# A change to a kernel

A Trainium2 kernel in Tile for eight cores. Each change is traced through the code before it is run; then its result is given, and at the end why.

## The inputs

From the reference program:

~~~python
kernel_name = 'mk_adj_preln_d1_adj_r2_1bc152'
_drawn_inputs = setup_float32
def setup_float32(seed: int=0):
    np.random.seed(seed)
    _w = jnp.asarray
    def _rec_inputs():
        import jax
        import jax.numpy as jnp
        _gk = jax.random.key(0)
        x = -0.0002928 + 1 * jax.random.normal(jax.random.fold_in(_gk, 1), (4096, 256), jnp.float32)
        _w = (1.0 + jnp.arange(4096, dtype=jnp.float32)) ** (-0.5)
        _w = _w / _w.mean()
        _pij = jnp.clip(0.00195312 * _w[:, None] * _w[None, :], 0.0, 1.0)
        _a = jax.random.uniform(jax.random.fold_in(_gk, 2), (4096, 4096)) < _pij
        _a = jnp.logical_or(_a, jnp.swapaxes(_a, -1, -2))
        _a = jnp.logical_or(_a, jnp.eye(4096, dtype=bool))
        _af = _a.astype(jnp.float32)
        _af = _af * jax.random.uniform(jax.random.fold_in(_gk, 3), (4096, 4096), jnp.float32, 0.05, 5.41998)
        adj = _af
        return (x, adj)
    x, adj = _rec_inputs()
    def _L0_gnn_setup():
        import jax, jax.numpy as jnp
        import numpy as np
        N = 4096
        D = 256
        key = jax.random.key(0)
        ks = jax.random.split(key, 6)
        s = 1.0 / np.sqrt(D)
        return {'x': jax.random.normal(ks[0], (N, D), jnp.float32), 'spatial_encoding': jax.random.normal(ks[1], (N, N), jnp.float32), 'edge_encoding': jax.random.normal(ks[2], (N, N), jnp.float32), 'Wq': jax.random.normal(ks[3], (D, D), jnp.float32) * s, 'bq': jnp.zeros((D,), jnp.float32), 'Wk': jax.random.normal(ks[4], (D, D), jnp.float32) * s, 'bk': jnp.zeros((D,), jnp.float32), 'Wv': jax.random.normal(ks[5], (D, D), jnp.float32) * s, 'bv': jnp.zeros((D,), jnp.float32)}
    _L0_gnn_all = _L0_gnn_setup()
    _L0_gnn_in = {k: v for k, v in _L0_gnn_all.items() if k in ('Wq', 'bq', 'Wk', 'bk', 'Wv', 'bv')}
    del _L0_gnn_all
    return {'x': x, 'adj': adj, 'L0_gnn_Wq': _L0_gnn_in['Wq'], 'L0_gnn_bq': _L0_gnn_in['bq'], 'L0_gnn_Wk': _L0_gnn_in['Wk'], 'L0_gnn_bk': _L0_gnn_in['bk'], 'L0_gnn_Wv': _L0_gnn_in['Wv'], 'L0_gnn_bv': _L0_gnn_in['bv']}
def setup_float32(seed=0):
    import zlib
    import numpy as np
    out = dict(_drawn_inputs(seed))
    spreads = {'L0_gnn_bq': (0.0, 0.71), 'L0_gnn_bk': (0.0, 0.8), 'L0_gnn_bv': (0.0, 0.1)}
    factors = {}
    for name, (base, spread) in spreads.items():
        noise = np.random.default_rng([zlib.crc32(name.encode()), seed]).standard_normal(out[name].shape)
        drawn = base * np.exp(spread * noise) if base else spread * noise
        out[name] = jnp.asarray(drawn.astype(out[name].dtype))
    for name, factor in factors.items():
        out[name] = (out[name] * factor).astype(out[name].dtype)
    return out
def setup_inputs():
    return {k: jnp.asarray(v).astype(jnp.bfloat16) for k, v in setup_float32(0).items()}
~~~

## The kernel

This version passes the check below.

~~~python
import concourse.bass as bass
from concourse import mybir
from concourse.masks import make_identity
F32 = mybir.dt.float32
BF16 = mybir.dt.bfloat16
U32 = mybir.dt.uint32
ALU = mybir.AluOpType
ACTF = mybir.ActivationFunctionType
AX = mybir.AxisListType
ENG = mybir.EngineType
GROUPS = [list(range(8))]
def input_shard_spec():
    return {}
def kernel(tc, ins, outs):
    nc = tc.nc
    x, adj = ins["x"], ins["adj"]
    Wq, bq, Wk = ins["L0_gnn_Wq"], ins["L0_gnn_bq"], ins["L0_gnn_Wk"]
    Wv, bv = ins["L0_gnn_Wv"], ins["L0_gnn_bv"]
    out = outs[0]
    pid_sp = nc.sync.partition_id()
    def after(one, other):
        tc.add_manual_dep(
            one.ins, other.ins.name,
            mybir.DependencyInfo(mybir.DependencyClass.Sync, mybir.DependencyReason.DATA), reason="dma order",
        )
    with (
        tc.tile_pool(name="const", bufs=1) as cp,
        tc.tile_pool(name="work", bufs=3) as wp,
        tc.tile_pool(name="psS", bufs=3, space=bass.MemoryType.PSUM) as psS,
        tc.tile_pool(name="psO", bufs=1, space=bass.MemoryType.PSUM) as psO,
        tc.tile_pool(name="psM", bufs=1, space=bass.MemoryType.PSUM) as psM,
        tc.manual_schedule(engines={ENG.PE, ENG.Activation, ENG.DVE, ENG.SP}),
    ):
        def big(name):
            return psS.tile([128, 1024], F32, name=name, tag="s")
        def small(name, shape=(128, 4), dt=F32):
            return psM.tile(list(shape), dt, name=name, tag="m")
        wq_sb = cp.tile([128, 2, 256], BF16, name="wq_sb")
        wk_sb = cp.tile([128, 2, 256], BF16, name="wk_sb")
        nc.scalar.dma_start(out=wq_sb[:], in_=Wq[:, :].rearrange("(h p) d -> p h d", p=128))
        nc.scalar.dma_start(out=wk_sb[:], in_=Wk[:, :].rearrange("(h p) d -> p h d", p=128))
        pid_act = nc.scalar.partition_id()
        xq = cp.tile([128, 2, 2, 256], BF16, name="xq")
        xv = x[:, :].rearrange("(a r b i p) d -> b a i r (p d)", a=4, r=8, b=2, i=32, p=2)
        for b in range(2):
            eng, pid = (nc.sync, pid_sp) if b == 0 else (nc.scalar, pid_act)
            eng.dma_start(
                out=xq[:, b].rearrange("q p d -> q (p d)"),
                in_=xv[b][:, :, bass.ds(pid, 1), :].rearrange("a i r e -> a i (r e)"),
            )
        adj_sb = [cp.tile([128, 4, 1024], BF16, name=f"adj{m}") for m in range(4)]
        av = adj[:, :].rearrange("(m r t j) (a k) -> m t a j r k", m=4, r=8, t=4, j=32, a=4)
        def load_adj(m, t, eng=nc.sync, pid=pid_sp):
            return eng.dma_start(
                out=adj_sb[m][:, t, :],
                in_=av[m, t][:, :, bass.ds(pid, 1), :].rearrange("a j r k -> a j (r k)"),
            )
        wv_sb = cp.tile([128, 2, 256], BF16, name="wv_sb")
        brow = cp.tile([1, 256], BF16, name="brow")
        bvb = cp.tile([128, 256], BF16, name="bvb")
        bvb3 = cp.tile([128, 128], BF16, name="bvb3")
        for t in range(3):
            load_adj(0, t)
        nc.gpsimd.dma_start(out=wv_sb[:], in_=Wv[:, :].rearrange("(h p) d -> p h d", p=128))
        nc.gpsimd.dma_start(out=brow[:], in_=bq[:].rearrange("(o d) -> o d", o=1))
        load_adj(0, 3, nc.gpsimd, nc.gpsimd.partition_id())
        eps = cp.tile([128, 1], F32, name="eps")
        nc.vector.memset(eps[:], 1e-5)
        ones = cp.tile([1, 8], BF16, name="ones")
        nc.vector.memset(ones[:], 1.0)
        junk = cp.tile([128, 2], F32, name="junk")
        nc.scalar.activation(out=junk[:, 0:1], in_=eps[:], func=ACTF.Abs_reciprocal_sqrt)
        zeros = cp.tile([128, 512], BF16, name="zeros")
        nc.vector.memset(zeros[:], 0.0)
        warm = psO.tile([128, 512], F32, name="warm", tag="O")
        def keep_busy(n, cols=512):
            for _ in range(n):
                nc.tensor.matmul(warm[:, 0:cols], lhsT=zeros[:, 0:128], rhs=zeros[:, 0:cols], start=True, stop=True)
        keep_busy(9)
        mr = cp.tile([128, 32], BF16, name="mr")
        nc.gpsimd.memset(mr[:], 0.0)
        ident = cp.tile([128, 128], BF16, name="ident")
        make_identity(nc, ident[:])
        m2i = cp.tile([128, 4], BF16, name="m2i")
        nc.gpsimd.tensor_scalar(out=m2i[:], in0=ident[:, 0:4], scalar1=-2.0, scalar2=None, op0=ALU.mult)
        V_own = cp.tile([128, 4, 2, 129], BF16, name="V_own")
        nc.gpsimd.memset(V_own[:, :, :, 128:129], 1.0)
        def unit(m, h):
            return 2 * max(m - 1, 0) + h
        xr = cp.tile([128, 256], BF16, name="xr")
        xr3 = cp.tile([128, 6, 128], BF16, name="xr3")
        hT_own = cp.tile([128, 2, 2, 128, 2], BF16, name="hT_own")
        sts, mvs, rss, hns = [], [], [], []
        for b in range(2):
            sts.append(wp.tile([128, 2, 6], F32, name="st", tag="st", bufs=2))
            mvs.append(wp.tile([128, 2, 2], F32, name="mv", tag="mv", bufs=2))
            rss.append(wp.tile([128, 2], F32, name="rs", tag="rs", bufs=2))
            hns.append(wp.tile([128, 2, 256], BF16, name="hn", tag="hn", bufs=2))
        def ln_stats(b, p):
            nc.vector.bn_stats(out=sts[b][:, p, :], in_=xq[:, b, p, :])
        def ln_std(b):
            for p in range(2):
                nc.vector.bn_aggr(out=mvs[b][:, p, :], in_=sts[b][:, p, :])
            nc.scalar.activation(
                out=rss[b][:], in_=mvs[b][:, :, 1], func=ACTF.Abs_reciprocal_sqrt, bias=eps[:], scale=1.0
            )
        def ln_scale(b):
            for p in range(2):
                nc.vector.tensor_scalar(
                    out=hns[b][:, p, :], in0=xq[:, b, p, :], scalar1=mvs[b][:, p, 0:1], scalar2=rss[b][:, p : p + 1],
                    op0=ALU.subtract, op1=ALU.mult,
                )
        def ln_flip(b, p):
            hps = psS.tile([128, 2, 128], BF16, name="hps", tag="s")
            for dh in range(2):
                nc.tensor.transpose(hps[:, dh, :], hns[b][:, p, 128 * dh : 128 * dh + 128], ident[:])
            return nc.scalar.activation(out=hT_own[:, b, :, :, p], in_=hps[:], func=ACTF.Relu)
        bqc = cp.tile([128, 2], BF16, name="bqc")
        bp = cp.tile([128, 2], F32, name="bp")
        ln_stats(0, 0)
        ln_stats(0, 1)
        ln_std(0)
        ln_scale(0)
        ln_stats(1, 0)
        ln_stats(1, 1)
        ln_flip(0, 0)
        ln_flip(0, 1)
        ln_std(1)
        ln_scale(1)
        A = cp.tile([128, 2, 256], BF16, name="A")
        aps = big("aps")
        for mh in range(2):
            for kh in range(2):
                nc.tensor.matmul(
                    aps[:, 256 * mh : 256 * mh + 256], lhsT=wq_sb[:, kh, 128 * mh : 128 * mh + 128],
                    rhs=wk_sb[:, kh, :], start=(kh == 0), stop=(kh == 1),
                )
        bps = small("bps")
        for h in range(2):
            nc.tensor.matmul(
                bps[:, h : h + 1], lhsT=brow[:, 128 * h : 128 * h + 128], rhs=ones[:, 0:1], start=True, stop=True
            )
        nc.scalar.copy(out=A[:].rearrange("d h e -> d (h e)"), in_=aps[:, 0:512])
        keep_busy(3)
        ln_flip(1, 0)
        last_relu = ln_flip(1, 1)
        wvT = cp.tile([128, 2, 256], BF16, name="wvT")
        wps = psS.tile([128, 2, 256], BF16, name="wps", tag="s")
        for vh in range(2):
            for dh in range(2):
                nc.tensor.transpose(
                    wps[:, dh, 128 * vh : 128 * vh + 128], wv_sb[:, vh, 128 * dh : 128 * dh + 128], ident[:]
                )
        nc.scalar.copy(out=wvT[:], in_=wps[:])
        nc.scalar.activation(out=junk[:, 1:2], in_=rss[1][:, 0:1], func=ACTF.Exp)
        nc.vector.tensor_copy(out=bqc[:], in_=bps[:, 0:2])
        bps2 = small("bps2")
        for eh in range(2):
            for kh in range(2):
                nc.tensor.matmul(
                    bps2[:, eh : eh + 1], lhsT=wk_sb[:, kh, 128 * eh : 128 * eh + 128], rhs=bqc[:, kh : kh + 1],
                    start=(kh == 0), stop=(kh == 1),
                )
        nc.vector.tensor_copy(out=bp[:], in_=bps2[:, 0:2])
        qp = cp.tile([128, 2, 2, 128, 2], BF16, name="qp")
        def q_proj(b):
            qps = big("qps")
            for eh in range(2):
                for dh in range(2):
                    nc.tensor.matmul(
                        qps[:, 256 * eh : 256 * eh + 256], lhsT=A[:, dh, 128 * eh : 128 * eh + 128],
                        rhs=hT_own[:, b, dh].rearrange("d c p -> d (c p)"), start=(dh == 0), stop=(dh == 1),
                    )
            for eh in range(2):
                nc.vector.tensor_scalar(
                    out=qp[:, eh, b].rearrange("e c p -> e (c p)"), in0=qps[:, 256 * eh : 256 * eh + 256],
                    scalar1=bp[:, eh : eh + 1], scalar2=1.0 / 32.0, op0=ALU.add, op1=ALU.mult,
                )
        q_proj(0)
        q_proj(1)
        vps = big("vps")
        for b in range(2):
            for p in range(2):
                for dh in range(2):
                    nc.tensor.matmul(
                        vps[:, 512 * b + 256 * p : 512 * b + 256 * p + 256], lhsT=hT_own[:, b, dh, :, p],
                        rhs=wvT[:, dh, :], start=(dh == 0), stop=(dh == 1),
                    )
        nc.scalar.copy(out=V_own[:, :, :, 0:128], in_=vps[:].rearrange("q (m c v) -> q m c v", m=4, c=2))
        hT = cp.tile([128, 8, 2, 2, 4, 64], BF16, name="hT")
        V = cp.tile([128, 8, 4, 2, 129], BF16, name="V")
        xb = cp.tile([128, 256], F32, name="xb")
        xb3 = cp.tile([128, 6, 128], F32, name="xb3")
        Stile, mxs, Sbs, Ps, PTs, Os = {}, {}, {}, {}, {}, {}
        mps, nps, nm = {}, {}, {}
        def open_group(m):
            if m not in mxs:
                mxs[m] = wp.tile([128, 3, 4], BF16, name="mx", tag="mx", bufs=4)
        def open_sb(m, t):
            if (m, t) not in Sbs:
                Sbs[m, t] = wp.tile([128, 1024], F32, name="sb", tag="sb", bufs=9)
        def qk_bank(m, t, S, rhs, dhs=range(2)):
            c0 = 32 * m + 16 * (t % 2)
            for dh in dhs:
                for a in range(4):
                    nc.tensor.matmul(
                        S[32 * a : 32 * a + 32, :],
                        lhsT=qp[:, dh, t // 2, c0 : c0 + 16, :].rearrange("e c p -> e (c p)"), rhs=rhs(dh, a),
                        start=(dh == 0), stop=(dh == 1), tile_position=(0, 32 * a),
                    )
        pairs = [[(2, 0)], [(3, 0)], [(0, 1), (1, 1)], [(2, 1)], [(3, 1)]]
        banks = {}
        def half_bank(t, b):
            if (t, b) not in banks:
                pair = [p for p in pairs if (t, b) in p]
                if pair:
                    S = big("S2")
                    for i, key in enumerate(pair[0]):
                        banks[key] = S[:, 512 * i : 512 * i + 512]
                elif t == 0:
                    banks[t, b] = psO.tile([128, 512], F32, name="S0", tag="O")[:]
                else:
                    banks[t, b] = small("S1", (128, 512))[:]
            return banks[t, b]
        def qk_half(m, t, b, dhs=range(2)):
            qk_bank(m, t, half_bank(t, b), lambda dh, a: hT[:, :, b, dh, a, :], dhs)
        def add_half(m, t, b):
            open_group(m)
            open_sb(m, t)
            return nc.vector.tensor_tensor_reduce(
                out=Sbs[m, t][:].rearrange("q (r b c) -> q r b c", r=8, b=2)[:, :, b, :],
                in0=banks[t, b].rearrange("q (r c) -> q r c", r=8),
                in1=adj_sb[m][:, t, :].rearrange("q (r b c) -> q r b c", r=8, b=2)[:, :, b, :],
                scale=1.0, scalar=-3.0e38, op0=ALU.add, op1=ALU.max, accum_out=mxs[m][:, 1 + b, t : t + 1],
            )
        def join_halves(m, t0, t1):
            return nc.vector.tensor_tensor(
                out=mxs[m][:, 0, t0:t1], in0=mxs[m][:, 1, t0:t1], in1=mxs[m][:, 2, t0:t1], op=ALU.max
            )
        def qk(m, t):
            Stile[m, t] = big("S")
            for h in range(2):
                qk_bank(
                    m, t, Stile[m, t][:, 512 * h : 512 * h + 512], lambda dh, a: hT[:, 4 * h : 4 * h + 4, :, dh, a, :]
                )
        def add(m, t):
            open_group(m)
            open_sb(m, t)
            nc.vector.tensor_tensor_reduce(
                out=Sbs[m, t][:], in0=Stile[m, t][:], in1=adj_sb[m][:, t, :],
                scale=1.0, scalar=-3.0e38, op0=ALU.add, op1=ALU.max, accum_out=mxs[m][:, 0, t : t + 1],
            )
        def mx_flip(m, t0, t1):
            mps[m, t0] = small("mps", (4, 128))
            nc.tensor.matmul(
                mps[m, t0][0 : t1 - t0], lhsT=mxs[m][:, 0, t0:t1], rhs=ident[:], start=True, stop=True,
                tile_position=(0, 0),
            )
        def mx_fold(m, t0, t1):
            n = t1 - t0
            nc.vector.tensor_reduce(
                out=mr[0:n], in_=mps[m, t0][0:n].rearrange("t (a j) -> t j a", a=4), axis=AX.X, op=ALU.max
            )
        def mx_back(m, t0, t1):
            n = t1 - t0
            nps[m, t0] = small("nps")
            for a in range(4):
                nc.tensor.matmul(
                    nps[m, t0][32 * a : 32 * a + 32, 0:n], lhsT=mr[:], rhs=m2i[:, 0:n],
                    start=True, stop=True, tile_position=(0, 32 * a),
                )
        def mx_out(m, t0, t1):
            nm[m] = nm.get(m) or wp.tile([128, 4], F32, name="nm", tag="nm", bufs=4)
            nc.scalar.copy(out=nm[m][:, t0:t1], in_=nps[m, t0][:, 0 : t1 - t0])
        def expo(m, t):
            Ps[m, t] = wp.tile([128, 1024], BF16, name="P", tag="P", bufs=6)
            nc.scalar.activation(
                out=Ps[m, t][:], in_=Sbs[m, t][:], func=ACTF.Exp, bias=nm[m][:, t : t + 1], scale=2.0
            )
        def flip(m, t):
            if m not in PTs:
                PTs[m] = cp.tile([128, 16, 4, 32], U32, name=f"PT{m}")
            nc.vector.transpose(
                out=PTs[m][:, :, t, :], in_=Ps[m, t][:].bitcast(U32).rearrange("q (b i) -> q b i", i=32)
            )
        def values(m, ks):
            PTb = PTs[m][:].bitcast(BF16).rearrange("k b t (j p) -> k b t j p", p=2)
            if m not in Os:
                Os[m] = psO.tile([128, 2, 129], F32, name="O", tag="O")
            for k in ks:
                b, r, p = k // 16, (k // 2) % 8, k % 2
                for t in range(4):
                    nc.tensor.matmul(
                        Os[m][32 * t : 32 * t + 32].rearrange("q c v -> q (c v)"), lhsT=PTb[:, 2 * r + b, t, :, p],
                        rhs=V[:, r, 2 * b + p].rearrange("k c v -> k (c v)"),
                        start=(k == 0), stop=(k == 31), tile_position=(0, 32 * t),
                    )
        def values_half(m, h, ks):
            PTb = PTs[m][:].bitcast(BF16).rearrange("k b t (j p) -> k b (t j) p", p=2)
            if (m, h) not in Os:
                pool, tag = (psO, "O") if m == 0 or (m, h) == (2, 0) else (psS, "s")
                Os[m, h] = pool.tile([128, 129], F32, name="Oh", tag=tag)
            for k in ks:
                b, r, p = k // 16, (k // 2) % 8, k % 2
                for c in range(2):
                    nc.tensor.matmul(
                        Os[m, h][64 * c : 64 * c + 64, :], lhsT=PTb[:, 2 * r + b, 64 * h : 64 * h + 64, p],
                        rhs=V[:, r, 2 * b + p, c, :], start=(k == 0), stop=(k == 31), tile_position=(0, 64 * c),
                    )
        every = cp.tile([128, 8, 256], BF16, name="every")
        ob = cp.tile([128, 256], BF16, name="ob")
        ri = cp.tile([128, 7], F32, name="ri")
        every3 = cp.tile([64, 6, 8, 256], BF16, name="every3")
        ob3 = cp.tile([128, 6, 128], BF16, name="ob3")
        def recip(m):
            nc.vector.reciprocal(out=ri[:, 6:7], in_=Os[m][:, 0, 128:129])
        def norm(m):
            ot = wp.tile([128, 256], F32, name="ot", tag="ot", bufs=2)
            nc.scalar.activation(
                out=ot[:].rearrange("q (c v) -> q c v", c=2), in_=Os[m][:, :, 0:128], func=ACTF.Copy, scale=ri[:, 6:7]
            )
            nc.gpsimd.tensor_tensor(out=ob[:], in0=ot[:], in1=xb[:], op=ALU.add)
        def recip_half(m, h):
            u = unit(m, h)
            nc.vector.reciprocal(out=ri[:, u : u + 1], in_=Os[m, h][:, 128:129])
        def norm_half_act(m, h):
            u = unit(m, h)
            ot = wp.tile([128, 128], F32, name="oth", tag="oth", bufs=2)
            nc.scalar.activation(out=ot[:], in_=Os[m, h][:, 0:128], func=ACTF.Copy, scale=ri[:, u : u + 1])
            nc.gpsimd.tensor_tensor(out=ob3[:, u, :], in0=ot[:], in1=xb3[:, u, :], op=ALU.add)
        def norm_half(m, h):
            u = unit(m, h)
            recip_half(m, h)
            return nc.vector.scalar_tensor_tensor(
                out=ob3[:, u, :], in0=Os[m, h][:, 0:128], scalar=ri[:, u : u + 1], in1=xb3[:, u, :],
                op0=ALU.mult, op1=ALU.add,
            )
        with tc.collective(replica_groups=GROUPS, shared_outs=[hT[:], V[:]], sems=5) as cc:
            s = cc.sems
            n, trig = [], []
            for k, (b, d0, d1) in enumerate([(0, 0, 2), (1, 0, 1), (1, 1, 2)]):
                n.append(cc.remote_dma_broadcast_einops(
                    hT[:, :, b, d0:d1].rearrange("d r h a c -> d r (h a c)"),
                    hT_own[:, b, d0:d1].rearrange("d h c p -> d (h c p)"),
                    remote_sem=s[k], repeat="R p f -> S p R f",
                ))
                trig.append(cc.last_trigger)
                cc.wait_inc(s[k], n[k], acquire=[hT[:, :, b, d0:d1]])
            for t in range(4):
                load_adj(1, t) if t else after(load_adj(1, t), last_relu)
            qk_half(0, 0, 0)
            qk_half(0, 2, 0)
            add_half(0, 0, 0)
            qk_half(0, 1, 0)
            v_gate = add_half(0, 2, 0)
            for b in range(2):
                n.append(cc.remote_dma_broadcast_einops(
                    V[:, :, 2 * b : 2 * b + 2].rearrange("d r m c v -> d r (m c v)"),
                    V_own[:, 2 * b : 2 * b + 2].rearrange("d m c v -> d (m c v)"),
                    remote_sem=s[3 + b], repeat="R p f -> S p R f",
                ))
                trig.append(cc.last_trigger)
                after(trig[-1], v_gate)
            qk_half(0, 3, 0)
            add_half(0, 1, 0)
            qk_half(0, 3, 1, [0])
            qk_half(0, 0, 1, [0])
            add_half(0, 3, 0)
            qk_half(0, 1, 1, [0])
            qk_half(0, 3, 1, [1])
            qk_half(0, 1, 1, [1])
            add_half(0, 3, 1)
            qk_half(0, 0, 1, [1])
            qk_half(0, 2, 1, [0])
            qk_half(0, 2, 1, [1])
            add_half(0, 1, 1)
            qk(1, 2)
            add_half(0, 0, 1)
            add_half(0, 2, 1)
            qk(1, 1)
            adj_gate = join_halves(0, 0, 4)
            after(load_adj(2, 0), adj_gate)
            for t in range(1, 4):
                load_adj(2, t)
            nc.sync.dma_start(
                out=xr[:],
                in_=x[1024:2048, :].rearrange("(r q) d -> q r d", r=8)[:, bass.ds(pid_sp, 1), :].rearrange(
                    "q r d -> q (r d)"
                ),
            )
            nc.sync.dma_start(out=bvb[:], in_=bv[:].rearrange("(o d) -> o d", o=1).to_broadcast([128, 256]))
            for t in range(4):
                load_adj(3, t)
            for m in (0, 2, 3):
                for c in range(2):
                    nc.sync.dma_start(
                        out=xr3[64 * c : 64 * c + 64, unit(m, 0) : unit(m, 0) + 2],
                        in_=x[1024 * m : 1024 * m + 1024, :].rearrange(
                            "(r h q) (c d) -> c q r h d", r=8, h=2, c=2
                        )[c][:, bass.ds(pid_sp, 1)].rearrange("q r h d -> q (r h) d"),
                    )
            nc.sync.dma_start(
                out=bvb3[:], in_=bv[:].rearrange("(c o d) -> c o d", c=2, o=1).to_broadcast([2, 64, 128])
            )
            for b in range(2):
                cc.wait_inc(s[3 + b], n[3 + b], acquire=[V[:, :, 2 * b : 2 * b + 2]])
        xb_add = nc.gpsimd.tensor_tensor(
            out=xb[:], in0=xr[:], in1=bvb[:], op=ALU.add
        )
        after(xb_add, trig[4])
        xb3_add = nc.gpsimd.tensor_tensor(
            out=xb3[:], in0=xr3[:], in1=bvb3[:].unsqueeze(1).to_broadcast([128, 6, 128]), op=ALU.add
        )
        after(xb3_add, trig[4])
        with tc.collective(replica_groups=GROUPS, shared_outs=[every[:], every3[:]], sems=7) as cc:
            def send(m):
                n = cc.remote_dma_broadcast_einops(every[:], ob[:], remote_sem=cc.sems[6], repeat="R p f -> S p R f")
                cc.wait_inc(cc.sems[6], n, acquire=[every[:]])
            def send_half(m, h):
                n, u = 0, unit(m, h)
                for c in range(2):
                    n += cc.remote_dma_broadcast_einops(
                        every3[:, u, :, 128 * c : 128 * c + 128], ob3[64 * c : 64 * c + 64, u, :],
                        remote_sem=cc.sems[u], repeat="R p f -> S p R f",
                    )
                cc.wait_inc(cc.sems[u], n, acquire=[every3[:, u]])
            add(1, 2)
            mx_flip(0, 0, 4)
            qk(1, 0)
            mx_fold(0, 0, 4)
            add(1, 1)
            mx_back(0, 0, 4)
            qk(1, 3)
            mx_out(0, 0, 4)
            expo(0, 1)
            add(1, 0)
            qk(2, 0)
            expo(0, 2)
            add(1, 3)
            qk(2, 1)
            expo(0, 0)
            flip(0, 1)
            qk(2, 3)
            expo(0, 3)
            flip(0, 0)
            mx_flip(1, 0, 4)
            flip(0, 2)
            values_half(0, 0, range(0, 8))
            flip(0, 3)
            values_half(0, 0, range(8, 16))
            mx_fold(1, 0, 4)
            values_half(0, 0, range(16, 24))
            add(2, 0)
            values_half(0, 0, range(24, 32))
            mx_back(1, 0, 4)
            recip_half(0, 0)
            qk(2, 2)
            add(2, 1)
            norm_half_act(0, 0)
            send_half(0, 0)
            mx_out(1, 0, 4)
            expo(1, 2)
            values_half(0, 1, range(0, 8))
            add(2, 3)
            values_half(0, 1, range(8, 16))
            expo(1, 1)
            values_half(0, 1, range(16, 24))
            add(2, 2)
            values_half(0, 1, range(24, 32))
            expo(1, 3)
            qk(3, 0)
            flip(1, 1)
            expo(1, 0)
            flip(1, 3)
            mx_flip(2, 0, 4)
            qk(3, 1)
            recip_half(0, 1)
            mx_fold(2, 0, 4)
            flip(1, 2)
            flip(1, 0)
            mx_back(2, 0, 4)
            qk(3, 3)
            mx_out(2, 0, 4)
            norm_half_act(0, 1)
            send_half(0, 1)
            expo(2, 3)
            add(3, 0)
            values(1, range(0, 4))
            expo(2, 2)
            values(1, range(4, 8))
            add(3, 1)
            values(1, range(8, 12))
            expo(2, 0)
            values(1, range(12, 16))
            flip(2, 2)
            values(1, range(16, 20))
            flip(2, 3)
            expo(2, 1)
            mx_flip(3, 0, 2)
            qk(3, 2)
            mx_fold(3, 0, 2)
            add(3, 3)
            mx_back(3, 0, 2)
            values_half(2, 1, range(0, 8))
            mx_out(3, 0, 2)
            expo(3, 1)
            add(3, 2)
            values_half(2, 1, range(8, 16))
            values(1, range(20, 24))
            expo(3, 0)
            flip(2, 1)
            mx_flip(3, 2, 4)
            values(1, range(24, 28))
            mx_fold(3, 2, 4)
            values(1, range(28, 32))
            mx_back(3, 2, 4)
            values_half(2, 1, range(16, 24))
            recip(1)
            flip(2, 0)
            norm(1)
            send(1)
            values_half(2, 1, range(24, 32))
            mx_out(3, 2, 4)
            flip(3, 0)
            expo(3, 3)
            values_half(2, 0, range(0, 8))
            flip(3, 1)
            values_half(2, 0, range(8, 16))
            expo(3, 2)
            flip(3, 3)
            values_half(2, 0, range(16, 32))
            norm_half(2, 1)
            send_half(2, 1)
            values_half(3, 0, range(0, 8))
            norm_half(2, 0)
            send_half(2, 0)
            values_half(3, 0, range(8, 16))
            flip(3, 2)
            values_half(3, 0, range(16, 32))
            values_half(3, 1, range(0, 8))
            norm_half(3, 0)
            send_half(3, 0)
            values_half(3, 1, range(8, 32))
            last_norm = norm_half(3, 1)
            send_half(3, 1)
            for m, h in ((0, 0), (0, 1), (1, None), (2, 1), (2, 0), (3, 0), (3, 1)):
                if h is None:
                    nc.sync.dma_start(
                        out=out[1024 * m : 1024 * m + 1024, :].rearrange("(r q) d -> q r d", r=8), in_=every[:]
                    )
                    continue
                store = nc.sync.dma_start(
                    out=out[1024 * m : 1024 * m + 1024, :].rearrange("(r h q) d -> h q r d", r=8, h=2)[h],
                    in_=every3[:, unit(m, h)],
                )
                if (m, h) in ((2, 0), (3, 0)):
                    after(store, last_norm)
~~~

## The check

Each version is built for the chip and then run in the instruction-level simulator with its race detector on. The run must end, and the outputs must be finite and agree with the reference within bounds. A version can fail by a data race, a semaphore race, a deadlock, NaN or inf, wrong values, a read of memory that it has not written, or a refusal by the build. The simulator fills memory that was never written with NaN and refuses most reads of bytes that still belong to an earlier tile. Tile gives a tile its slot at its first write; tiles of one tag take their slots in the order in which the code first writes them, while other ready work may be reordered; a deadlock over slots is found when the kernel is built.

## Change 1, to the kernel above

~~~diff
--- before.py
+++ after.py
@@ -250,6 +250,28 @@
                 out=Sbs[m, t][:], in0=Stile[m, t][:], in1=adj_sb[m][:, t, :],
                 scale=1.0, scalar=-3.0e38, op0=ALU.add, op1=ALU.max, accum_out=mxs[m][:, 0, t : t + 1],
             )
+        Scs, Shs = {}, {}
+        def copy_out(m, t):
+            open_group(m)
+            open_sb(m, t)
+            Scs[m, t] = wp.tile([128, 1024], F32, name="sc", tag="sc", bufs=2)
+            nc.scalar.copy(out=Scs[m, t][:], in_=Stile[m, t][:])
+        def sum16(m, t):
+            Shs[m, t] = wp.tile([128, 1024], BF16, name="sh", tag="sh", bufs=2)
+            nc.gpsimd.tensor_tensor(out=Shs[m, t][:], in0=Scs[m, t][:], in1=adj_sb[m][:, t, :], op=ALU.add)
+        def sum32(m, t):
+            nc.gpsimd.tensor_tensor(out=Sbs[m, t][:], in0=Scs[m, t][:], in1=adj_sb[m][:, t, :], op=ALU.add)
+        def max16(m, t):
+            nc.vector.tensor_scalar(
+                out=Shs[m, t][:], in0=Shs[m, t][:], scalar1=0.0, scalar2=-3.0e38, op0=ALU.add, op1=ALU.max,
+                accum_out=mxs[m][:, 0, t : t + 1],
+            )
+        def bias_whole():
+            nc.gpsimd.tensor_tensor(out=xb[:], in0=xr[:], in1=bvb[:], op=ALU.add)
+        def bias_halves():
+            nc.gpsimd.tensor_tensor(
+                out=xb3[:], in0=xr3[:], in1=bvb3[:].unsqueeze(1).to_broadcast([128, 6, 128]), op=ALU.add
+            )
         def mx_flip(m, t0, t1):
             mps[m, t0] = small("mps", (4, 128))
             nc.tensor.matmul(
@@ -314,20 +336,24 @@
         ob3 = cp.tile([128, 6, 128], BF16, name="ob3")
         def recip(m):
             nc.vector.reciprocal(out=ri[:, 6:7], in_=Os[m][:, 0, 128:129])
+        ots = {}
         def norm(m):
-            ot = wp.tile([128, 256], F32, name="ot", tag="ot", bufs=2)
+            ot = ots[m] = wp.tile([128, 256], F32, name="ot", tag="ot", bufs=2)
             nc.scalar.activation(
                 out=ot[:].rearrange("q (c v) -> q c v", c=2), in_=Os[m][:, :, 0:128], func=ACTF.Copy, scale=ri[:, 6:7]
             )
-            nc.gpsimd.tensor_tensor(out=ob[:], in0=ot[:], in1=xb[:], op=ALU.add)
+        def resid(m):
+            nc.gpsimd.tensor_tensor(out=ob[:], in0=ots[m][:], in1=xb[:], op=ALU.add)
         def recip_half(m, h):
             u = unit(m, h)
             nc.vector.reciprocal(out=ri[:, u : u + 1], in_=Os[m, h][:, 128:129])
         def norm_half_act(m, h):
             u = unit(m, h)
-            ot = wp.tile([128, 128], F32, name="oth", tag="oth", bufs=2)
+            ot = ots[m, h] = wp.tile([128, 128], F32, name="oth", tag="oth", bufs=2)
             nc.scalar.activation(out=ot[:], in_=Os[m, h][:, 0:128], func=ACTF.Copy, scale=ri[:, u : u + 1])
-            nc.gpsimd.tensor_tensor(out=ob3[:, u, :], in0=ot[:], in1=xb3[:, u, :], op=ALU.add)
+        def resid_half(m, h):
+            u = unit(m, h)
+            nc.gpsimd.tensor_tensor(out=ob3[:, u, :], in0=ots[m, h][:], in1=xb3[:, u, :], op=ALU.add)
         def norm_half(m, h):
             u = unit(m, h)
             recip_half(m, h)
@@ -350,8 +376,7 @@
                 load_adj(1, t) if t else after(load_adj(1, t), last_relu)
             qk_half(0, 0, 0)
             qk_half(0, 2, 0)
-            add_half(0, 0, 0)
-            qk_half(0, 1, 0)
+            qk_half(0, 3, 0)
             v_gate = add_half(0, 2, 0)
             for b in range(2):
                 n.append(cc.remote_dma_broadcast_einops(
@@ -361,23 +386,26 @@
                 ))
                 trig.append(cc.last_trigger)
                 after(trig[-1], v_gate)
-            qk_half(0, 3, 0)
+            qk_half(0, 1, 0)
+            add_half(0, 3, 0)
+            qk_half(0, 2, 1, [0])
+            qk_half(0, 3, 1, [0])
+            add_half(0, 0, 0)
+            qk_half(0, 0, 1, [0])
+            qk_half(0, 2, 1, [1])
+            qk_half(0, 3, 1, [1])
+            add_half(0, 2, 1)
+            qk_half(0, 1, 1, [0])
+            qk_half(0, 1, 1, [1])
+            qk_half(0, 0, 1, [1])
+            add_half(0, 3, 1)
+            qk(2, 0)
+            add_half(0, 1, 1)
+            add_half(0, 0, 1)
+            qk(1, 2)
+            copy_out(2, 0)
             add_half(0, 1, 0)
-            qk_half(0, 3, 1, [0])
-            qk_half(0, 0, 1, [0])
-            add_half(0, 3, 0)
-            qk_half(0, 1, 1, [0])
-            qk_half(0, 3, 1, [1])
-            qk_half(0, 1, 1, [1])
-            add_half(0, 3, 1)
-            qk_half(0, 0, 1, [1])
-            qk_half(0, 2, 1, [0])
-            qk_half(0, 2, 1, [1])
-            add_half(0, 1, 1)
-            qk(1, 2)
-            add_half(0, 0, 1)
-            add_half(0, 2, 1)
-            qk(1, 1)
+            qk(1, 3)
             adj_gate = join_halves(0, 0, 4)
             after(load_adj(2, 0), adj_gate)
             for t in range(1, 4):
@@ -404,14 +432,6 @@
             )
             for b in range(2):
                 cc.wait_inc(s[3 + b], n[3 + b], acquire=[V[:, :, 2 * b : 2 * b + 2]])
-        xb_add = nc.gpsimd.tensor_tensor(
-            out=xb[:], in0=xr[:], in1=bvb[:], op=ALU.add
-        )
-        after(xb_add, trig[4])
-        xb3_add = nc.gpsimd.tensor_tensor(
-            out=xb3[:], in0=xr3[:], in1=bvb3[:].unsqueeze(1).to_broadcast([128, 6, 128]), op=ALU.add
-        )
-        after(xb3_add, trig[4])
         with tc.collective(replica_groups=GROUPS, shared_outs=[every[:], every3[:]], sems=7) as cc:
             def send(m):
                 n = cc.remote_dma_broadcast_einops(every[:], ob[:], remote_sem=cc.sems[6], repeat="R p f -> S p R f")
@@ -426,117 +446,126 @@
                 cc.wait_inc(cc.sems[u], n, acquire=[every3[:, u]])
             add(1, 2)
             mx_flip(0, 0, 4)
+            qk(1, 1)
+            mx_fold(0, 0, 4)
+            add(1, 3)
+            mx_back(0, 0, 4)
             qk(1, 0)
-            mx_fold(0, 0, 4)
-            add(1, 1)
-            mx_back(0, 0, 4)
-            qk(1, 3)
             mx_out(0, 0, 4)
             expo(0, 1)
+            add(1, 1)
+            qk(3, 0)
+            expo(0, 0)
             add(1, 0)
-            qk(2, 0)
+            qk(2, 2)
             expo(0, 2)
-            add(1, 3)
+            flip(0, 0)
             qk(2, 1)
-            expo(0, 0)
             flip(0, 1)
-            qk(2, 3)
             expo(0, 3)
-            flip(0, 0)
+            flip(0, 2)
             mx_flip(1, 0, 4)
-            flip(0, 2)
             values_half(0, 0, range(0, 8))
+            copy_out(3, 0)
             flip(0, 3)
+            sum16(2, 0)
             values_half(0, 0, range(8, 16))
             mx_fold(1, 0, 4)
             values_half(0, 0, range(16, 24))
-            add(2, 0)
+            add(2, 1)
             values_half(0, 0, range(24, 32))
             mx_back(1, 0, 4)
+            qk(2, 3)
             recip_half(0, 0)
-            qk(2, 2)
-            add(2, 1)
+            add(2, 2)
+            sum32(2, 0)
             norm_half_act(0, 0)
-            send_half(0, 0)
             mx_out(1, 0, 4)
-            expo(1, 2)
+            expo(1, 0)
             values_half(0, 1, range(0, 8))
             add(2, 3)
             values_half(0, 1, range(8, 16))
-            expo(1, 1)
+            expo(1, 3)
             values_half(0, 1, range(16, 24))
-            add(2, 2)
+            sum16(3, 0)
+            max16(2, 0)
             values_half(0, 1, range(24, 32))
-            expo(1, 3)
-            qk(3, 0)
-            flip(1, 1)
-            expo(1, 0)
+            expo(1, 2)
             flip(1, 3)
             mx_flip(2, 0, 4)
             qk(3, 1)
+            mx_fold(2, 0, 4)
+            flip(1, 0)
+            expo(1, 1)
+            bias_whole()
             recip_half(0, 1)
-            mx_fold(2, 0, 4)
-            flip(1, 2)
-            flip(1, 0)
             mx_back(2, 0, 4)
-            qk(3, 3)
+            qk(3, 2)
+            max16(3, 0)
             mx_out(2, 0, 4)
             norm_half_act(0, 1)
+            flip(1, 1)
+            expo(2, 3)
+            bias_halves()
+            qk(3, 3)
+            flip(1, 2)
+            expo(2, 0)
+            flip(2, 3)
+            values(1, range(0, 4))
+            add(3, 1)
+            values(1, range(4, 8))
+            resid_half(0, 0)
+            send_half(0, 0)
+            expo(2, 2)
+            values(1, range(8, 12))
+            resid_half(0, 1)
             send_half(0, 1)
-            expo(2, 3)
-            add(3, 0)
-            values(1, range(0, 4))
-            expo(2, 2)
-            values(1, range(4, 8))
-            add(3, 1)
-            values(1, range(8, 12))
-            expo(2, 0)
+            add(3, 3)
+            sum32(3, 0)
             values(1, range(12, 16))
+            expo(2, 1)
+            values(1, range(16, 20))
+            mx_flip(3, 0, 2)
             flip(2, 2)
-            values(1, range(16, 20))
-            flip(2, 3)
-            expo(2, 1)
-            mx_flip(3, 0, 2)
-            qk(3, 2)
+            values(1, range(20, 28))
             mx_fold(3, 0, 2)
-            add(3, 3)
+            add(3, 2)
             mx_back(3, 0, 2)
             values_half(2, 1, range(0, 8))
             mx_out(3, 0, 2)
             expo(3, 1)
-            add(3, 2)
             values_half(2, 1, range(8, 16))
-            values(1, range(20, 24))
-            expo(3, 0)
             flip(2, 1)
             mx_flip(3, 2, 4)
-            values(1, range(24, 28))
+            values(1, range(28, 32))
+            expo(3, 0)
             mx_fold(3, 2, 4)
-            values(1, range(28, 32))
+            flip(2, 0)
             mx_back(3, 2, 4)
             values_half(2, 1, range(16, 24))
             recip(1)
-            flip(2, 0)
+            mx_out(3, 2, 4)
+            values_half(2, 1, range(24, 32))
+            flip(3, 0)
             norm(1)
-            send(1)
-            values_half(2, 1, range(24, 32))
-            mx_out(3, 2, 4)
-            flip(3, 0)
             expo(3, 3)
             values_half(2, 0, range(0, 8))
+            resid(1)
+            send(1)
             flip(3, 1)
             values_half(2, 0, range(8, 16))
-            expo(3, 2)
-            flip(3, 3)
-            values_half(2, 0, range(16, 32))
             norm_half(2, 1)
             send_half(2, 1)
+            expo(3, 2)
+            values_half(2, 0, range(16, 32))
             values_half(3, 0, range(0, 8))
             norm_half(2, 0)
             send_half(2, 0)
             values_half(3, 0, range(8, 16))
+            flip(3, 3)
+            values_half(3, 0, range(16, 24))
             flip(3, 2)
-            values_half(3, 0, range(16, 32))
+            values_half(3, 0, range(24, 32))
             values_half(3, 1, range(0, 8))
             norm_half(3, 0)
             send_half(3, 0)
~~~

### Trace

1. Hunks in order.
 - Helpers: `copy_out` (ACT, PSUM to new tag `sc`, [128,1024] F32, bufs=2), `sum16` (Pool, new tag `sh`, [128,1024] BF16, bufs=2), `sum32` (Pool, writes `Sbs`), `max16` (DVE, in place on `Shs`, accumulates into `mxs`), `bias_whole` and `bias_halves` (Pool, `xb`, `xb3`).
 - `norm` and `norm_half_act` are split; the Pool adds become `resid` and `resid_half` through `ots`.
 - Group 0 half banks are reordered; `qk(2, 0)` and `copy_out(2, 0)` enter the first collective, and `qk(1, 3)` replaces `qk(1, 1)`.
 - `xb_add`, `xb3_add` and their `after(..., trig[4])` edges are removed.
 - The main sequence is reordered over tags `s`, `O`, `m`, `sb`, `P`.

2. Tag `s` has 3 slots of two banks. New first writes are: (2,0) half, (3,0) half, (2,1) half, (3,1) half, the pair (0,1)/(1,1), then `qk` of (2,0), (1,2), (1,3), (1,1), (1,0), (3,0), (2,2), (2,1), (2,3), (3,1), (3,2), (3,3), then Oh(2,1), Oh(3,0), Oh(3,1).
 - First trips: the fourth tile needs `add_half(0, 2, 0)`, the fifth needs `add_half(0, 3, 0)`, and `qk(2, 0)` needs `add_half(0, 2, 1)`. All stand earlier.
 - Middle: `qk(1, 1)` needs the slot of (2,0), read only by `copy_out(2, 0)`, which is earlier on ACT. `qk(2, 3)` needs `copy_out(3, 0)`, also earlier.
 - Last: Oh(2,1) needs `add(3, 1)`, Oh(3,0) needs `add(3, 3)`, Oh(3,1) needs `add(3, 2)`. Every release precedes its reuse, so no cycle forms here.

3. Tags `O` and `m` have one bank each. In `O`, S0 is read by `add_half(0, 0, 0)` before Oh(0,0). `norm_half_act(0, 0)` precedes `values_half(0, 1, range(0, 8))`, `norm_half_act(0, 1)` precedes `values(1, range(0, 4))`, and `norm(1)` precedes `values_half(2, 0, range(0, 8))`. In `m`, `add_half(0, 1, 0)` precedes `mx_flip(0, 0, 4)`, and each `mx_out` precedes the next `mx_flip`. Closed.

4. Does any add read a half bank before both `dh` halves are accumulated? (2,1) and (3,1) both get [0] and then [1] before their adds. (1,1) gets both, and `qk_half(0, 0, 1, [1])` precedes `add_half(0, 0, 1)`. The pair (0,1)/(1,1) uses columns 0:512 and 512:1024, which are different banks. The Trainium skill on PSUM says that `first_mm` clears bits over one bank and the written quadrants, so neither interleaved group clears the other. All eight half maxima are written before `join_halves(0, 0, 4)`.

5. Tag `sb` has 9 slots. First writes: (0,2), (0,3), (0,0), (0,1), (1,2), (1,3), (1,1), (1,0), (2,1), then (2,2) needing `expo(0, 1)`, (2,0) by `sum32` needing `expo(0, 0)`, (2,3) needing `expo(0, 2)`, (3,1) needing `expo(0, 3)`, (3,3) needing `expo(1, 0)`, (3,0) needing `expo(1, 3)`, (3,2) needing `expo(1, 2)`. Each exponential is earlier. The early `open_sb` in `copy_out` takes no slot before a write.

6. Tag `P` has 6 slots. The seventh, `expo(1, 2)`, needs `flip(0, 0)`; the twelfth, `expo(2, 1)`, needs `flip(1, 0)`; the sixteenth, `expo(3, 2)`, needs `flip(2, 2)`. All stand earlier. The flips for t=0,1 of each group precede `values_half(m, 0)`, those for t=2,3 precede `values_half(m, 1)`, and all four of group 1 precede `values(1)`. The k ranges still cover 0 to 31 without a gap.

7. New reads and maxima. `sum16` and `sum32` read `Scs`, written by `copy_out`, and `adj_sb`, written by the SP loads. Both operands are SBUF, so GpSimd is legal. `expo(2, 0)` follows `sum32(2, 0)`, and `expo(3, 0)` follows `sum32(3, 0)`. `max16(2, 0)` precedes `mx_flip(2, 0, 4)`; `max16(3, 0)` and `add(3, 1)` precede `mx_flip(3, 0, 2)`.
 - Does the BF16 rounding in `sh` change values? `mxs` is BF16 already, rounding is monotone, and the maximum only shifts the exponent while `expo` reads the F32 sum. Values hold if `op1=ALU.max` is the accumulating operation; the Trainium skill does not say which operation `accum_out` uses, so a little doubt stays.

8. Do the removed `after` edges matter? They kept the bias adds behind the V triggers on Pool. `bias_whole` waits for `xr`, loaded on SP behind `adj_gate`; `adj_gate` comes from `join_halves`, which does not need V. Even an early placement on Pool would therefore not wait on the triggers it delays. `resid_half(0, 0)` follows `bias_halves`, `resid(1)` follows `bias_whole`, and `norm_half(2, 1)` on DVE follows `bias_halves`. `oth` has two slots for two tiles. Closed.

9. Space. The new tags cost 2 × 4096 + 2 × 2048 = 12288 bytes a partition, which is not small, and no `bufs` is lowered. The sum per partition, padded to 32 bytes:
 - `const`, early: wq, wk, xq 4096; four adj 32768; wv 1024; brow 512; bvb 512; bvb3 256; eps, ones, junk 96; zeros 1024; mr 64; ident 256; m2i 32; V_own 2080; xr 512; xr3 1536; hT_own 2048; bqc, bp 64. Running total 46880.
 - `const`, later: A and wvT 2048; qp 2048; hT 16384; V 16512; xb 1024; xb3 3072; four PT 32768; every 4096; ob 512; ri 32; every3 24576 (64 partitions, but the bytes are reserved on all); ob3 1536. Total 151488.
 - `work`: st 128, mv 64, rs 64, hn 2048, mx 128, sb 9 × 4096 = 36864, nm 128, P 6 × 2048 = 12288, ot 2048, oth 1024. Total 54784.
 - Before: 151488 + 54784 = 206272 bytes. After: 218560 bytes.

10. Which limit applies? The Trainium skill's SBUF page gives 224 KiB active on trn2 and about 208 KiB usable once the 16 KiB descriptor scratch is set aside. 208 KiB is 212992 bytes. The old total fits with 6720 bytes to spare; the new one is 5568 bytes over. Padding is not the cause: it amounts to a few hundred bytes.
 - Could something share bytes? Without `offset=`, tags share slots only within themselves. Both pools stay open to the end of the kernel, and the `const` tiles carry distinct names. `ot`, `oth`, `st` and `hn` keep their own slots. No printed line frees 5568 bytes.
 - The kernel issues DMAs from `nc.gpsimd`, so the scratch is in use. Only a smaller carveout than the page states would let 218560 bytes fit under 229376.

11. Weighing. Slot order, half-bank accumulation, flips, sends and the Pool adds all close. The one certain-looking fault is the allocation: `sc` and `sh` take the pools from 206272 to 218560 bytes against 212992. It would be met while building, before any instruction runs. The meaning of `accum_out` on `tensor_scalar` is a lesser doubt. The forecast is a build refusal for lack of SBUF space; the doubt is the exact size of the reserve.

Verdict before the run: the build refuses it (chance of passing: 22 in 100).

### Result

The version was refused by the build.

~~~text
ValueError: Not enough space for pool "work" with 65.5 kb per partition, max_allocated=0 in MemoryType.SB. There was 59.90625 kb per partition left
Pool allocated at kernel.py:38
~~~

## Trying a fix

Steps 9 and 10 found it: "work" asks 65.5 kb with 59.90625 kb left, 5728 bytes short; their reckoning missed by 160. `sc` and `sh` add the 12 kb. The repair must free that much; PT3 can take dead PT0's 8192 bytes, keeping both double buffers.

~~~diff
--- before.py
+++ after.py
@@ -302,5 +302,5 @@
         def flip(m, t):
             if m not in PTs:
-                PTs[m] = cp.tile([128, 16, 4, 32], U32, name=f"PT{m}")
+                PTs[m] = cp.tile([128, 16, 4, 32], U32, name=f"PT{m}", tag=f"PT{m % 3}")
             nc.vector.transpose(
                 out=PTs[m][:, :, t, :], in_=Ps[m, t][:].bitcast(U32).rearrange("q (b i) -> q b i", i=32)
~~~

Pool "const" shrinks by 8 kb, leaving 67.90625 kb for 65.5 kb. PT3's first write, `flip(3, 0)`, must wait for PT0's last reader, `values_half(0, 1, range(24, 32))`. That reader is far earlier on PE, and `recip_half(0, 1)`, earlier on DVE, already waits for it, so no cycle forms. The remaining doubt is a fault the build hid, chiefly the meaning of `accum_out` in `max16`. Chance of passing: 83 in 100.

The patched version passed the check.

The run confirms that sharing one slot between PT0 and PT3 frees enough space and closes no cycle; on a chip the patched version was not run. The pass also removes the forecast's doubt about `accum_out` for the check. The patch cures the fault and keeps `sc` and `sh` double-buffered. It gives up only PT3's own slot: `flip(3, 0)` now waits for group 0's last values, which `recip_half(0, 1)` already awaits. What had to be freed was the missing 5728 bytes, not the whole 12 kb; the shared slot gives 8192.

## Why change 1 failed

The rule comes from the message and the code: both pools stay open for the whole kernel, and each tag holds `bufs` slots of its own, whether or not its tiles are still in use. Before the change, `work` needed 54784 bytes of the 61344 that `const` left it, so these lines were protected by 6560 bytes to spare.

On a chip. The build refuses this version, so no program exists and nothing reaches a chip.

The trace in hindsight. The forecast was right, and steps 9 and 10 decided it. Step 10 has two figures off by 160 bytes: "6720 bytes to spare" is 6560, and "5568 bytes over" is 5728, because the message's room plus the printed `const` sum of 151488 gives 212832, not 212992. No printed line explains those 160 bytes. Step 10 found no sharing in the code as it stood, but one tag on the PT tiles can provide it. The doubt in step 7 about `accum_out` is not settled by the refusal; the patched version keeps `max16` and passes, so in the simulator the step's condition holds.

To carry over. When a change adds staging tags to a pool that stays open with others, sum every tag's slots times bytes in both pools against the room left. A tile whose users finish early can give up its dedicated space to a later tile through a shared tag.
